# A change to a kernel

A Trainium2 kernel in raw Bass. Each change is traced through the code before it is run; then its result is given, and at the end why.

## The inputs

From the reference program:

~~~python
kernel_name = 'mk_xattn_ffn_d1_seqx_r4_6728f7'
~~~

The reference program's inputs, by name, type and shape:

~~~text
x: float32 [4, 1024, 256]
ctx_1024: float32 [4, 64, 256]
L0_xattn_Wq: float32 [256, 256]
L0_xattn_bq: float32 [256]
L0_xattn_Wk: float32 [256, 256]
L0_xattn_bk: float32 [256]
L0_xattn_Wv: float32 [256, 256]
L0_xattn_bv: float32 [256]
L0_ffn_gate_w: float32 [256, 8]
L0_ffn_w1: float32 [8, 256, 1024]
L0_ffn_w2: float32 [8, 1024, 256]
~~~

## The kernel

This version passes the check below. Parts that the changes do not touch are left out, as marked.

~~~python
from contextlib import ExitStack
import concourse.bass as bass
# ... lines 3 to 9 stand in the diff
ACT = mybir.ActivationFunctionType
AX = mybir.AxisListType
P = 128
EPS = 1e-5
def wait_count(eng, sem, n):
    if isinstance(n, int) and n <= 0:
        return
    eng.wait_ge(sem, n)
def build(nc, x, ctx_in, Wq, bq, Wk, bk, Wv, bv, gate_w, w1, w2, out):
    B, T, C = x.shape
    S = ctx_in.shape[1]
    E, _, H = w1.shape
    CAP = 2 * T // E
    TC = T // P
    NC = B * TC
    KC = C // P
    HC = H // P
    GT = 4
    NG = NC // GT
    GB = TC // GT
    LB = CAP // P
    UB = 2
    NU = B // UB
    NL = UB * LB
    UT = NL * P
    ST = NU * HC
    BITS, RB = 30, 2
    KT = 2 ** RB - 1
    ROUNDS = BITS // RB
    HB = B // 2
    EX = E + 1
    SX = S + EX
    CX = C + EX
    assert KC == 2 and UT == 512 and B * S == 2 * P and NC * E == 256
    xn_dram = nc.dram_tensor("xn_rows", (B * T, C), F32, kind="Internal").ap()
    pr_dram = nc.dram_tensor("prob_rows", (B * T, E), F32, kind="Internal").ap()
# ... lines 46 to 50 left out
    with ExitStack() as stack:
        def sb(name, shape, dt):
            return stack.enter_context(nc.sbuf_tensor(name, shape, dt))
        def sem(name):
            return stack.enter_context(nc.semaphore(name))
        bank = [stack.enter_context(nc.psum_tensor(f"bank{i}", [P, 512], F32)) for i in range(4)]
# ... lines 57 to 72 stand in the diff
        ctx_sb = sb("ctx_sb", [P, KC, C], F32)
        bk_sb = sb("bk_sb", [P, KC], F32)
# ... lines 75 to 79 left out
        wkT = sb("wkT", [P, KC, C], F32)
# ... lines 81 to 83 left out
        qk_bias = sb("qk_bias", [P, B, S], F32)
        v_sb = sb("v_sb", [S, B, CX], F32)
# ... lines 86 to 93 stand in the diff
        score = sb("score", [P, GT, S], F32)
        nmax = sb("nmax", [P, GT], F32)
        prb = sb("prb", [P, GT, S], F32)
        psums = sb("psums", [P, GT], F32)
        prbT = sb("prbT", [S, GT * P], F32)
# ... lines 99 to 103 left out
        ss2 = sb("ss2", [P, NC], F32)
        ve2 = sb("ve2", [P, NC], F32)
        rs2 = sb("rs2", [P, NC], F32)
        nb2 = sb("nb2", [P, NC], F32)
        gmax = sb("gmax", [P, NC], F32)
# ... lines 109 to 127 stand in the diff
        w2raw = sb("w2raw", [P, HC, C], F32)
        w1hi = sb("w1hi", [P, HC, KC, P], F32R)
        w1lo = sb("w1lo", [P, HC, KC, P], F32R)
        w2hi = sb("w2hi", [P, HC, C], F32R)
        w2lo = sb("w2lo", [P, HC, C], F32R)
        xg = [sb(f"xg{g}", [P, NL, C], F32) for g in range(NU)]
        pg = [sb(f"pg{g}", [P, NL, E], F32) for g in range(NU)]
        pcol = [sb(f"pcol{g}", [P, NL], F32) for g in range(NU)]
        xhi = [sb(f"xhi{g}", [P, KC, UT], F32R) for g in range(NU)]
        xlo = [sb(f"xlo{g}", [P, KC, UT], F32R) for g in range(NU)]
# ... lines 138 to 147 left out
        consts = sem("consts")
        bits_set = sem("bits_set")
# ... lines 150 to 159 left out
        stats1 = sem("stats1")
        mean1 = sem("mean1")
        var1 = sem("var1")
        rstd1 = sem("rstd1")
        xc_ready = sem("xc_ready")
        xc_turned = sem("xc_turned")
        xcT_ready = sem("xcT_ready")
        scored = sem("scored")
        score_ready = sem("score_ready")
# ... lines 169 to 176 left out
        squared = sem("squared")
        ve2_ready = sem("ve2_ready")
        rstd2 = sem("rstd2")
# ... lines 180 to 183 left out
        settled = sem("settled")
        xn_stored = sem("xn_stored")
# ... lines 186 to 202 stand in the diff
        sidx_ready = sem("sidx_ready")
        raw_loaded = sem("raw_loaded")
        w1_hi = sem("w1_hi")
        w2_hi = sem("w2_hi")
        first_split = sem("first_split")
# ... lines 208 to 213 stand in the diff
        pcol_ready = sem("pcol_ready")
        ff1_done = sem("ff1_done")
# ... lines 216 to 220 left out
        dve_passed = sem("dve_passed")
        pe_passed = sem("pe_passed")
        pool_passed = sem("pool_passed")
# ... lines 224 to 229 stand in the diff
            for j in range(LAST + 1):
                body(j)
                if j in after:
                    after[j]()
            with eng.Fori(LAST + 1, NG) as j:
# ... lines 235 to 240 stand in the diff
            return x_all[:].rearrange("p b c d -> p (b c) d")[:, bass.ts(g, GT), :]
        def run_experts(eng, body):
# ... lines 243 to 247 left out
        def _(sp):
# ... lines 249 to 252 left out
            sp.dma_start(xcols(0), x_g[:, 0, 0]).then_inc(x_first, 16)
# ... lines 254 to 265 left out
            def step(j):
# ... lines 267 to 274 left out
            sp.wait_ge(soft, 6)
            sp.dma_start(pr_v, prob[:].rearrange("p b c e -> p b (c e)")).then_inc(pr_stored, 16)
# ... lines 277 to 283 left out
            run_experts(sp, load_next)
# ... lines 285 to 321 stand in the diff
                                   ALU.subtract).then_inc(first_split, 1)
            for j in range(HC - 1):
# ... lines 324 to 339 stand in the diff
                    at = bass.IndirectOffsetOnAxis(ap=sidx[:, g * NL + i:g * NL + i + 1], axis=0)
                    pool.indirect_dma_start(out=out_rows, out_offset=at, in_=ysb[g][:, i, :], in_offset=None,
# ... lines 342 to 361 stand in the diff
                pool.sem_inc(settled, 1)
            pool.wait_ge(rows_stored, 16 * NG)
# ... lines 364 to 366 left out
        def _(act):
            act.wait_ge(folded, 1)
            act.activation(ctxT[:].rearrange("p k s -> p (k s)"), bank[0][:], ACT.Copy).then_inc(ctxT_ready, 1)
            def setup():
                act.wait_ge(kv_loaded, 48)
                act.wait_ge(folded, 3)
                act.activation(kT[:, 0], bank[3][:, 0:256], ACT.Identity, bias=bk_sb[:, 0:1]).then_inc(kT0_ready, 1)
# ... lines 374 to 379 left out
                act.activation(wvT[:, :, C:CX], wide[:, 2, 16:16 + KC * EX].rearrange("p (k s) -> p k s", k=KC),
                               ACT.Copy).then_inc(wvT_ready, 1)
                act.activation(bv_ext[:, C:CX], wide[0:1, 2, 64:64 + EX], ACT.Copy).then_inc(wvT_ready, 1)
            def values():
                act.wait_ge(folded, 9)
                act.activation(v_sb[:], wide[0:S, :, 0:CX], ACT.Copy).then_inc(v_ready, 1)
            def step(j):
                if active(j, 1):
                    g = j - 1
                    for k in range(KC):
                        act.wait_ge(xc_turned, KC * g + k + 1)
                        act.activation(xcT[:, k], bank[k][:], ACT.Copy).then_inc(xcT_ready, 1)
                if active(j, 2):
# ... lines 393 to 405 stand in the diff
                    act.wait_ge(extra_ready, 3 * g + 3)
                    m, ss = columns_of(nm2, g), columns_of(ss2, g)
                    for i in range(GT):
                        act.wait_ge(x1_ready, GT * g + i + 1)
                        act.activation(sq[:, i, :], xcols(g)[:, i, :], ACT.Square, bias=m[:, i:i + 1],
                                       accum_out=ss[:, i:i + 1]).then_inc(squared, 1)
# ... lines 412 to 419 left out
            act.wait_ge(soft, 3)
            pr = prob[:].rearrange("p b c e -> p (b c e)")
            act.activation(pr, pr, ACT.Exp).then_inc(gexp, 1)
            act.wait_ge(rows_stored, 16 * NG)
            act.wait_ge(nb2_ready, 1)
            with act.Fori(0, NG) as g:
                m, rs = columns_of(nb2, g), columns_of(rs2, g)
                for i in range(GT):
# ... lines 428 to 433 stand in the diff
                act.activation(w2hi[:, j], w2raw[:, j], ACT.Copy).then_inc(w2_hi, 1)
            act.wait_ge(raw_loaded, 32)
            for j in range(HC):
# ... lines 437 to 445 stand in the diff
                    act.wait_ge(h_split, n - 1)
                act.activation(hraw[s % 2][:], bank[s % 2][:], ACT.Gelu).then_inc(gelu_done, 1)
            def y_rows(g, e):
# ... lines 449 to 452 left out
                for i in range(NL):
                    a = act.activation(ysb[g][:, i, :], bank[4 + 2 * g + i // 2][:, (i % 2) * C:(i % 2 + 1) * C],
# ... lines 455 to 461 stand in the diff
                for s in range(ST):
                    if s in (1, 2):
                        x_part(1, s - 1, 2 * NU * e + 2 + s)
                    if s in (10, 11) and not last:
                        x_part(0, s - 10, 2 * NU * (e + 1) + s - 9)
# ... lines 467 to 484 left out
        @block.tensor
# ... lines 486 to 492 stand in the diff
                    for r in range(2):
                        t = turn(dst[:, k * 256 + r * P:k * 256 + (r + 1) * P], src[:, r, k * P:(k + 1) * P])
# ... lines 495 to 541 left out
            def step(j):
# ... lines 543 to 569 left out
                if active(j, 2):
# ... lines 571 to 574 left out
                    wait_count(pe, x1_ready, GT * g)
                    for i in range(GT):
                        t = pe.matmul(wide[:, i, 0:CX], prbT[:, i * P:(i + 1) * P],
# ... lines 578 to 621 stand in the diff
                if j == 0:
                    pe.wait_ge(x_split, 2 * NU * e + 2 * (g + 1))
# ... lines 624 to 633 left out
            def ff2(s, n, e):
# ... lines 635 to 638 left out
                for i in range(NL):
                    o = bank[4 + 2 * g + i // 2][:, (i % 2) * C:(i % 2 + 1) * C]
                    for m, (hh, w) in enumerate(((hhi, w2hi), (hhi, w2lo), (hlo, w2hi))):
                        t = pe.matmul(o, hh[s % 4][:, i * P:(i + 1) * P], w[:, j, :],
# ... lines 643 to 656 stand in the diff
                for s in range(ST):
                    if s + 2 < ST:
                        ff1(s + 2, ST * e + s + 2, e)
# ... lines 660 to 678 stand in the diff
                dve.wait_ge(folded, 3)
                dve.tensor_scalar(kT[:, 1], wide[:, 3, 0:256], bk_sb[:, 1:2], None, ALU.add).then_inc(kT1_ready, 1)
                dve.wait_ge(folded, 4)
                for k in range(KC):
                    dve.tensor_tensor(qk[:, k, :, S:S + E], gate_sb[:, k].unsqueeze(1).to_broadcast([P, B, E]),
                                      wide[:, 2, 0:E].unsqueeze(1).to_broadcast([P, B, E]),
                                      ALU.subtract).then_inc(gate_ready, 1)
                dve.wait_ge(folded, 7)
                dve.tensor_copy(qk_bias[:].rearrange("p b s -> p (b s)"), wide[:, 1, 0:B * S]).then_inc(qk_bias_ready, 1)
# ... lines 688 to 708 stand in the diff
                    def residual(i):
                        dve.scalar_tensor_tensor(out=xcg[:, i, :], in0=wide[:, i, 0:C], scalar=rinv[:, i:i + 1],
                                                 in1=xcg[:, i, :], op0=ALU.mult, op1=ALU.add).then_inc(x1_ready, 1)
                    dve.wait_ge(attended, g + 1)
                    dve.wait_ge(rinv_ready, g + 1)
                    dve.tensor_tensor(extra_v[:], wide[:, :, C:CX], rinv[:].unsqueeze(2).to_broadcast([P, GT, EX]),
                                      ALU.mult).then_inc(extra_ready, 1)
                    residual(0)
                    dve.wait_ge(extra_ready, 3 * g + 1)
                    dve.tensor_tensor(ex, ex, extra_v[:], ALU.add).then_inc(extra_ready, 1)
                    residual(1)
                    dve.wait_ge(extra_ready, 3 * g + 2)
                    dve.scalar_tensor_tensor(out=columns_of(nm2, g).unsqueeze(2), in0=ex[:, :, E:EX], scalar=-1.0,
                                             in1=columns_of(nm1, g).unsqueeze(2),
# ... lines 723 to 728 stand in the diff
                    dve.wait_ge(rstd1, g + 1)
                    if isinstance(g, int) and g == 0:
# ... lines 731 to 737 stand in the diff
                    dve.tensor_copy(columns_of(extra, g),
                                    bank[2][:, 0:GT * SX].rearrange("p (i s) -> p i s", i=GT)[:, :, S:SX])
                if active(j, 2):
                    g = j - 2
                    dve.wait_ge(exp_done, g + 1)
                    wait_count(dve, x1_ready, GT * g)
                    dve.reciprocal(rinv[:], psums[:]).then_inc(rinv_ready, 1)
                if active(j, 1):
# ... lines 746 to 757 stand in the diff
            dve.tensor_reduce(gmax[:], logits, AX.X, ALU.max).then_inc(soft, 1)
            dve.wait_ge(soft, 2)
            dve.tensor_tensor(pr, logits, gmax[:].unsqueeze(2).to_broadcast([P, NC, E]), ALU.subtract).then_inc(soft, 1)
            dve.wait_ge(gexp, 1)
            dve.tensor_reduce(gsum[:], pr, AX.X, ALU.add).then_inc(soft, 1)
            dve.wait_ge(soft, 4)
# ... lines 764 to 857 stand in the diff
                dve.wait_ge(gelu_done, n + 1)
                dve.tensor_copy(hhi[s % 4][:], hraw[s % 2][:]).then_inc(h_hi, 1)
                dve.wait_ge(h_hi, n + 1)
                dve.tensor_tensor(hlo[s % 4][:], hraw[s % 2][:], hhi[s % 4][:].bitcast(F32),
                                  ALU.subtract).then_inc(h_split, 1)
# ... lines 863 to 876 stand in the diff
                for s in range(ST):
                    if s == 0:
# ... lines 879 to 905 stand in the diff
                        dve.tensor_tensor(w1lo[:, j], w1raw[:, :, bass.ts(j, P)], w1hi[:, j].bitcast(F32),
                                          ALU.subtract).then_inc(w1_split, 1)
                    if s > HC and not last:
                        j = s - HC - 1
                        dve.wait_ge(w2_hi, HC * (e + 1) + j + 1)
                        dve.tensor_tensor(w2lo[:, j], w2raw[:, j], w2hi[:, j].bitcast(F32),
                                          ALU.subtract).then_inc(w2_split, 1)
# ... lines 913 to 932 left out
~~~

## The check

Each version is built for the chip and then run in the instruction-level simulator with its race detector on. The run must end, and the outputs must be finite and agree with the reference within bounds. A version can fail by a data race, a semaphore race, a deadlock, NaN or inf, wrong values, a read of memory that it has not written, or a refusal by the build. The simulator fills memory that was never written with NaN and refuses most reads of bytes that still belong to an earlier tile.

## Change 1, to the kernel above

~~~diff
--- before.py
+++ after.py
@@ -3,7 +3,6 @@
 from concourse import mybir
 F32 = mybir.dt.float32
 F32R = mybir.dt.float32r
-BF16 = mybir.dt.bfloat16
 F16 = mybir.dt.float16
 I32 = mybir.dt.int32
 ALU = mybir.AluOpType
@@ -57,16 +56,17 @@
         wide = stack.enter_context(nc.psum_tensor("wide", [P, 4, 512], F32))
         bank += [wide[:, i] for i in range(4)]
         identf = sb("identf", [P, P], F32)
-        identb = sb("identb", [P, P], BF16)
-        onesb = sb("onesb", [P, P], BF16)
-        before = sb("before", [P, P], BF16)
+        onesb = sb("onesb", [P, P], F16)
+        before = sb("before", [P, P], F16)
         ones_row = sb("ones_row", [1, P], F32)
-        slot_no = sb("slot_no", [P, P], F16)
-        tok_no = sb("tok_no", [P, B, TC, E], F32)
+        slot_no = sb("slot_no", [P, P, TC], F16)
+        tok_no = sb("tok_no", [P, B, E, TC], F16)
+        warm = sb("warm", [P, 1], F32)
+        go_on = sb("go_on", [P, 2, B, E, TC], F16)
         row0 = sb("row0", [P, B * LB], F32)
         neghalf = sb("neghalf", [P, NC], F32)
         inv_c = sb("inv_c", [P, P], F32)
-        cand_off = sb("cand_off", [P, B, KT, E], I32)
+        step_bits = sb("step_bits", [P, ROUNDS, KT + 1, E], I32)
         wk_sb = sb("wk_sb", [P, KC, C], F32)
         wq_sb = sb("wq_sb", [P, KC, C], F32)
         wv_sb = sb("wv_sb", [P, KC, C], F32)
@@ -86,8 +86,8 @@
         x_all = sb("x_all", [P, B, TC, C], F32)
         st1 = sb("st1", [P, GT, 6], F32)
         mv1 = sb("mv1", [P, GT, 2], F32)
-        ve1 = sb("ve1", [P, GT], F32)
-        rs1 = sb("rs1", [P, GT], F32)
+        ve1 = sb("ve1", [P, NC], F32)
+        rs1 = sb("rs1", [P, NC], F32)
         nm1 = sb("nm1", [P, NC], F32)
         xc = sb("xc", [P, GT, C], F32)
         xcT = sb("xcT", [P, KC, GT * P], F32)
@@ -109,19 +109,17 @@
         gsum = sb("gsum", [P, NC], F32)
         prob = sb("prob", [P, B, TC, E], F32)
         floor_ = sb("floor", [P, B, E], F32)
-        cand = sb("cand", [P, B, KT, E], I32)
-        over = sb("over", [P, B, TC, KT * E], BF16)
+        cand = sb("cand", [P, B, KT + 1, E], F32)
+        over = sb("over", [P, B, TC, KT * E], F16)
         reached = sb("reached", [P, B, KT + 1, E], F32)
-        above = sb("above", [P, B, TC, E], BF16)
-        tied = sb("tied", [P, B, TC, E], BF16)
-        pos_a = sb("pos_a", [P, B, TC, E], F32)
-        pos_t = sb("pos_t", [P, B, TC, E], F32)
-        second = sb("second", [P, B, TC, E], F32)
-        slot_of = sb("slot_of", [P, B * TC, E], F32)
-        tok_val = sb("tok_val", [P, B * TC, E, LB], F16)
-        slot_e = sb("slot_e", [P, B * TC], F32)
-        val_e = sb("val_e", [P, B * TC, LB], F16)
-        onehot = sb("onehot", [P, B * TC, P], F16)
+        mask = sb("mask", [P, 2, B, E, TC], F16)
+        upto = sb("upto", [P, 2, B, E, TC], F16)
+        place = sb("place", [P, 2, B, E, TC], F16)
+        slot_any = sb("slot_any", [P, B, E, TC], F16)
+        second = sb("second", [P, B, E, TC], F16)
+        slot_of = sb("slot_of", [P, B, E, TC], F16)
+        tok_val = sb("tok_val", [P, B, E, LB, TC], F16)
+        onehot = sb("onehot", [P, B, P, TC], F16)
         gidx = sb("gidx", [P, B * LB], I32)
         sidx = sb("sidx", [P, B * LB], I32)
         w1raw = sb("w1raw", [P, KC, H], F32)
@@ -186,17 +184,16 @@
         soft = sem("soft")
         gexp = sem("gexp")
         pr_stored = sem("pr_stored")
-        floor_set = sem("floor_set")
-        off_ready = [sem(f"off_ready{h}") for h in range(2)]
+        bits_ready = sem("bits_ready")
         cand_ready = [sem(f"cand_ready{h}") for h in range(2)]
         over_ready = [sem(f"over_ready{h}") for h in range(2)]
         counted = [sem(f"counted{h}") for h in range(2)]
         reached_ready = [sem(f"reached_ready{h}") for h in range(2)]
         floor_ready = [sem(f"floor_ready{h}") for h in range(2)]
         masks = sem("masks")
+        summed = sem("summed")
         ranked = sem("ranked")
         placed = sem("placed")
-        col_ready = sem("col_ready")
         onehot_ready = sem("onehot_ready")
         listed = sem("listed")
         gidx_ready = sem("gidx_ready")
@@ -208,6 +205,7 @@
         w1_split = sem("w1_split")
         w2_split = sem("w2_split")
         gathered = [sem(f"gathered{g}") for g in range(NU)]
+        prob_gathered = [sem(f"prob_gathered{g}") for g in range(NU)]
         xg_turned = sem("xg_turned")
         x_hi = sem("x_hi")
         x_split = sem("x_split")
@@ -224,6 +222,7 @@
         def keep_wait(eng, passed):
             eng.sem_inc(passed, 1)
         LAST = 3
+        N_CONST = 13
         def active(j, stage):
             return not isinstance(j, int) or 0 <= j - stage < NG
         def run_steps(eng, body, after={}):
@@ -235,6 +234,10 @@
                 body(j)
             for j in range(NG, NG + LAST):
                 body(j)
+                if j in after:
+                    after[j]()
+        def counts(h):
+            return bank[h][:, 0:HB * (KT + 1) * E].rearrange("p (b n) -> p b n", b=HB)
         def columns_of(ap, g):
             return ap[:, bass.ts(g, GT)]
         def xcols(g):
@@ -285,37 +288,44 @@
         @block.gpsimd
         def _(pool):
             pool.memset(identf[:], 0.0).then_inc(bits_set, 1)
-            pool.memset(identb[:], 0.0).then_inc(bits_set, 1)
             pool.memset(before[:], 1.0).then_inc(bits_set, 1)
             pool.memset(ones_row[:], 1.0).then_inc(consts, 1)
             pool.memset(inv_c[:], 1.0 / C).then_inc(consts, 1)
             pool.memset(qk[:, :, :, SX - 1:SX], 1.0 / C).then_inc(consts, 1)
             pool.memset(neghalf[:], -0.5).then_inc(consts, 1)
+            pool.memset(go_on[:], 1.0).then_inc(bits_set, 1)
             pool.wait_ge(bits_set, 3)
-            for m in (identf, identb):
-                pool.affine_select(out=m[:], in_=m[:], compare_op=ALU.not_equal, fill=1.0, base=0,
-                                   pattern=[[-1, P]], channel_multiplier=1).then_inc(consts, 1)
+            pool.affine_select(out=identf[:], in_=identf[:], compare_op=ALU.not_equal, fill=1.0, base=0,
+                               pattern=[[-1, P]], channel_multiplier=1).then_inc(consts, 1)
             pool.affine_select(out=before[:], in_=before[:], compare_op=ALU.is_gt, fill=0.0, base=0,
                                pattern=[[1, P]], channel_multiplier=-1).then_inc(consts, 1)
             pool.memset(onesb[:], 1.0).then_inc(consts, 1)
             pool.memset(floor_[:], 0.0).then_inc(consts, 1)
-            pool.iota(cand_off[:], [[0, B], [1, KT], [0, E]], base=1, channel_multiplier=0).then_inc(consts, 1)
-            pool.iota(slot_no[:], [[1, P]], base=1, channel_multiplier=0,
+            pool.memset(go_on[:, :, :, :, 0:1], 0.0).then_inc(consts, 1)
+            pool.iota(step_bits[:], [[0, ROUNDS], [1, KT + 1], [0, E]], base=0, channel_multiplier=0).then_inc(consts, 1)
+            pool.iota(slot_no[:], [[1, P], [0, TC]], base=1, channel_multiplier=0,
                       allow_small_or_imprecise_dtypes=True).then_inc(consts, 1)
-            pool.iota(tok_no[:], [[0, B], [1, TC], [0, E]], base=0, channel_multiplier=TC,
+            pool.iota(tok_no[:], [[0, B * E], [1, TC]], base=0, channel_multiplier=TC,
                       allow_small_or_imprecise_dtypes=True).then_inc(consts, 1)
             pool.iota(row0[:], [[T, B], [0, LB]], base=0, channel_multiplier=0,
                       allow_small_or_imprecise_dtypes=True).then_inc(consts, 1)
-            pool.wait_ge(consts, 4)
+            pool.wait_ge(consts, N_CONST)
             def step(j):
                 if active(j, 0):
                     g = j
+                    wait_count(pool, xc_turned, KC * g)
+                    pool.wait_ge(mean1, g + 1)
+                    pool.tensor_tensor(xc[:], xcols(g), columns_of(nm1, g).unsqueeze(2).to_broadcast([P, GT, C]),
+                                       ALU.add).then_inc(xc_ready, 1)
                     pool.wait_ge(var1, g + 1)
-                    wait_count(pool, score_ready, g)
-                    pool.tensor_tensor(rs1[:], ve1[:], neghalf[:, 0:GT], ALU.pow).then_inc(rstd1, 1)
-            run_steps(pool, step)
-            pool.wait_ge(ve2_ready, 1)
-            pool.tensor_tensor(rs2[:], ve2[:], neghalf[:], ALU.pow).then_inc(rstd2, 1)
+                    pool.tensor_tensor(columns_of(rs1, g), columns_of(ve1, g), neghalf[:, 0:GT],
+                                       ALU.pow).then_inc(rstd1, 1)
+            def factors(lo, hi, n):
+                pool.wait_ge(ve2_ready, n)
+                pool.tensor_tensor(rs2[:, lo:hi], ve2[:, lo:hi], neghalf[:, lo:hi], ALU.pow).then_inc(rstd2, 1)
+            run_steps(pool, step, {NG: lambda: factors(0, NC - 3 * GT, 1), NG + 1: lambda: factors(NC - 3 * GT, NC - 2 * GT, 2),
+                                   NG + 2: lambda: factors(NC - 2 * GT, NC - GT, 3)})
+            factors(NC - GT, NC, 4)
             for j in range(HC):
                 pool.wait_ge(w1_hi, j + 1)
                 pool.tensor_tensor(w1lo[:, j], w1raw[:, :, bass.ts(j, P)], w1hi[:, j].bitcast(F32),
@@ -324,16 +334,15 @@
                 pool.wait_ge(w2_hi, j + 1)
                 pool.tensor_tensor(w2lo[:, j], w2raw[:, j], w2hi[:, j].bitcast(F32),
                                    ALU.subtract).then_inc(first_split, 1)
-            def gather(g, e):
-                keep_wait(pool, pool_passed)
+            def gather_to(dst, rows, g, done):
                 for i in range(NL):
                     at = bass.IndirectOffsetOnAxis(ap=gidx[:, g * NL + i:g * NL + i + 1], axis=0)
-                    pool.indirect_dma_start(out=xg[g][:, i, :], out_offset=None, in_=xn_dram,
-                                            in_offset=at).then_inc(gathered[g], 16)
-                for i in range(NL):
-                    at = bass.IndirectOffsetOnAxis(ap=gidx[:, g * NL + i:g * NL + i + 1], axis=0)
-                    pool.indirect_dma_start(out=pg[g][:, i, :], out_offset=None, in_=pr_dram,
-                                            in_offset=at).then_inc(gathered[g], 16)
+                    pool.indirect_dma_start(out=dst[g][:, i, :], out_offset=None, in_=rows,
+                                            in_offset=at).then_inc(done[g], 16)
+            def gather(g):
+                keep_wait(pool, pool_passed)
+                gather_to(xg, xn_dram, g, gathered)
+                gather_to(pg, pr_dram, g, prob_gathered)
             def scatter(g):
                 keep_wait(pool, pool_passed)
                 for i in range(NL):
@@ -342,20 +351,22 @@
                                             compute_op=ALU.add).then_inc(rows_added, 16)
             pool.wait_ge(xn_stored, 16 * B)
             pool.wait_ge(pr_stored, 16)
-            pool.wait_ge(gidx_ready, 1)
-            gather(0, 0)
-            gather(1, 0)
+            for g in range(NU):
+                pool.wait_ge(gidx_ready, g + 1)
+                gather_to(xg, xn_dram, g, gathered)
+            for g in range(NU):
+                gather_to(pg, pr_dram, g, prob_gathered)
             def expert(e, last):
                 if not last:
-                    pool.wait_ge(gidx_ready, e + 2)
+                    pool.wait_ge(gidx_ready, NU * (e + 2))
                     pool.wait_ge(xg_turned, 2 * NU * e + 4)
-                    gather(0, e + 1)
+                    gather(0)
                 pool.wait_ge(sidx_ready, e + 1)
                 pool.wait_ge(y_ready, 2 * e + 1)
                 scatter(0)
                 if not last:
                     pool.wait_ge(pcol_ready, 2 * e + 2)
-                    gather(1, e + 1)
+                    gather(1)
                 pool.wait_ge(y_ready, 2 * e + 2)
                 scatter(1)
                 pool.wait_ge(rows_added, 16 * NU * NL * (e + 1))
@@ -393,13 +404,6 @@
                     g = j - 2
                     act.wait_ge(prb_turned, g + 1)
                     act.activation(prbT[:], bank[3][0:S, :], ACT.Copy).then_inc(prbT_ready, 1)
-                if active(j, 0):
-                    g = j
-                    act.wait_ge(mean1, g + 1)
-                    m = columns_of(nm1, g)
-                    for i in range(GT):
-                        a = act.activation(xc[:, i, :], xcols(g)[:, i, :], ACT.Identity, bias=m[:, i:i + 1])
-                    a.then_inc(xc_ready, 1)
                 if active(j, 3):
                     g = j - 3
                     wait_count(act, squared, GT * g)
@@ -428,6 +432,7 @@
                     a = act.activation(xcols(g)[:, i, :], xcols(g)[:, i, :], ACT.Identity, bias=m[:, i:i + 1],
                                        scale=rs[:, i:i + 1])
                 a.then_inc(xn2_ready, 1)
+            act.activation(warm[:], neghalf[:, 0:1], ACT.Gelu)
             def w1_part(j, n):
                 act.activation(w1hi[:, j], w1raw[:, :, bass.ts(j, P)], ACT.Copy).then_inc(w1_hi, 1)
             def w2_part(j, n):
@@ -437,9 +442,9 @@
                 w1_part(j, 0)
             for j in range(HC - 1):
                 w2_part(j, 0)
-            def x_part(g, k, n):
+            def x_part(g, k, n, src=2):
                 act.wait_ge(xg_turned, n)
-                act.activation(xhi[g][:, k], bank[2][:], ACT.Copy).then_inc(x_hi, 1)
+                act.activation(xhi[g][:, k], bank[src][:], ACT.Copy).then_inc(x_hi, 1)
             def gelu(s, n):
                 act.wait_ge(ff1_done, n + 1)
                 if not (isinstance(n, int) and n < 2):
@@ -455,7 +460,7 @@
                                        ACT.Copy, scale=pcol[g][:, i:i + 1])
                 a.then_inc(y_ready, 1)
             for k in range(KC):
-                x_part(0, k, k + 1)
+                x_part(0, k, k + 1, 2 - k)
             gelu(0, 0)
             gelu(1, 1)
             def expert(e, last):
@@ -486,7 +491,7 @@
         def _(pe):
             def turn(dst, src, ident=identf):
                 return pe.transpose(dst, src, ident[:])
-            pe.wait_ge(consts, 6)
+            pe.wait_ge(consts, N_CONST)
             pe.wait_ge(kv_loaded, 48)
             for dst, src in ((bank[0], ctx_sb), (bank[1], wk_sb)):
                 for k in range(KC):
@@ -578,44 +583,30 @@
                                       v_sb[:, bass.ds(g // GB, 1), :], start=True, stop=True)
                     t.then_inc(attended, 1)
             run_steps(pe, step, {1: values})
-            pe.wait_ge(consts, 13)
             with pe.Fori(0, ROUNDS) as r:
                 for h in range(2):
                     pe.wait_ge(over_ready[h], r + 1)
                     for c in range(TC):
-                        t = pe.matmul(bank[h][:, 0:HB * KT * E].rearrange("p (b n) -> p b n", b=HB), onesb[:],
+                        t = pe.matmul(counts(h)[:, :, E:], onesb[:],
                                       over[:, h * HB:(h + 1) * HB, c, :], start=(c == 0), stop=(c == TC - 1))
                     t.then_inc(counted[h], 1)
-            pe.wait_ge(masks, 2)
-            def shape4(ap):
-                return ap.rearrange("p (b c e) -> p b c e", b=B, c=TC)
-            def over_all(ap):
-                return ap.unsqueeze(2).to_broadcast([P, B, TC, E])
-            for dst, m in ((bank[2], above), (bank[3], tied)):
-                o = shape4(dst[:, 0:NC * E])
-                for c in range(TC):
-                    pe.matmul(o, before[:], over_all(m[:, :, c, :]), start=(c == 0), stop=False,
-                              skip_group_check=True)
-                if m is tied:
-                    for c in range(TC):
-                        pe.matmul(o, onesb[:], over_all(above[:, :, c, :]), start=False, stop=False,
-                                  skip_group_check=True)
-                for c in range(TC):
-                    t = pe.matmul(o[:, :, c:TC, :], identb[:],
-                                  m[:, :, c, :].unsqueeze(2).to_broadcast([P, B, TC - c, E]),
-                                  start=False, stop=(c == TC - 1), skip_group_check=True)
-                t.then_inc(ranked, 1)
-            def list_batch(b, n):
+            pe.wait_ge(summed, 2)
+            sums = upto[:].rearrange("p m b e c -> p (m b e) c")[:, :, TC - 1]
+            pe.matmul(bank[2][:, 0:2 * B * E], before[:], sums, start=True, stop=False, skip_group_check=True)
+            pe.matmul(bank[2][:, B * E:2 * B * E], onesb[:], sums[:, 0:B * E], start=False, stop=True,
+                      skip_group_check=True).then_inc(ranked, 1)
+            def list_batch(b, e, n):
                 pe.wait_ge(onehot_ready, n)
                 for c in range(TC):
-                    t = pe.matmul(bank[3][:, b * LB:(b + 1) * LB], onehot[:, b * TC + c, :], val_e[:, b * TC + c, :],
+                    t = pe.matmul(bank[3][:, b * LB:(b + 1) * LB], onehot[:, b, :, c],
+                                  tok_val[:, b, bass.ds(e, 1), :, c].rearrange("p e l -> p (e l)"),
                                   start=(c == 0), stop=(c == TC - 1))
                 t.then_inc(listed, 1)
-            def turn_rows(g, k, n, first=False):
-                if not first:
+            def turn_rows(g, k, n, src=None):
+                if src is None:
                     pe.wait_ge(x_split, n)
                 for i in range(NL):
-                    t = turn(bank[2][:, i * P:(i + 1) * P], xg[g][:, i, k * P:(k + 1) * P])
+                    t = turn(bank[src or 2][:, i * P:(i + 1) * P], xg[g][:, i, k * P:(k + 1) * P])
                 t.then_inc(xg_turned, 1)
             def ff1(s, n, e):
                 g, j = s // HC, s % HC
@@ -643,14 +634,11 @@
                                       start=(j == 0 and m == 0 and i % 2 == 0), stop=(j == HC - 1 and m == 2),
                                       skip_group_check=True)
                 t.then_inc(ff2_done, 1)
-            pe.wait_ge(placed, 2)
             for b in range(B):
-                list_batch(b, b + 1)
-            pe.wait_ge(gathered[0], 16 * 2 * NL)
-            pe.wait_ge(ranked, 2)
-            pe.wait_ge(placed, 3)
+                list_batch(b, 0, b + 1)
+            pe.wait_ge(gathered[0], 16 * NL)
             for k in range(KC):
-                turn_rows(0, k, k, first=(k == 0))
+                turn_rows(0, k, k, src=2 - k)
             ff1(0, 0, 0)
             ff1(1, 1, 0)
             def expert(e, last):
@@ -660,19 +648,23 @@
                     elif not last:
                         ff1(s + 2 - ST, ST * e + s + 2, e + 1)
                     if s == 1:
-                        pe.wait_ge(gathered[1], 16 * 2 * NL * (e + 1))
+                        pe.wait_ge(gathered[1], 16 * NL * (e + 1))
                     if s in (1, 2):
                         turn_rows(1, s - 1, 2 * NU * e + 1 + s)
                     if s == 10 and not last:
-                        pe.wait_ge(gathered[0], 16 * 2 * NL * (e + 2))
+                        pe.wait_ge(gathered[0], 16 * NL * (e + 2))
                     if s in (10, 11) and not last:
                         turn_rows(0, s - 10, 2 * NU * (e + 1) + s - 10)
                     if 1 <= s <= B and not last:
-                        list_batch(s - 1, B * (e + 1) + s)
+                        list_batch(s - 1, e + 1, B * (e + 1) + s)
                     ff2(s, ST * e + s, e)
             run_experts(pe, expert)
         @block.vector
         def _(dve):
+            dve.wait_ge(consts, N_CONST)
+            for r in range(ROUNDS):
+                dve.tensor_scalar(step_bits[:, r], step_bits[:, r], BITS - RB * (r + 1), None,
+                                  ALU.logical_shift_left).then_inc(bits_ready, 1)
             dve.wait_ge(folded, 2)
             dve.tensor_copy(wkT[:].rearrange("p k s -> p (k s)"), bank[1][:]).then_inc(wkT_ready, 1)
             def setup():
@@ -688,21 +680,6 @@
             def step(j):
                 if isinstance(j, int) and j < 3:
                     dve.wait_ge((x_first, x_second, x_rest)[j], 16 * (1, 1, B - 1)[j])
-                if active(j, 0):
-                    g = j
-                    wait_count(dve, rstd1, g)
-                    keep_wait(dve, dve_passed)
-                    for i in range(GT):
-                        t = dve.bn_stats(st1[:, i, :], xcols(g)[:, i, :])
-                    t.then_inc(stats1, 1)
-                    dve.wait_ge(stats1, 2 * g + 1)
-                    keep_wait(dve, dve_passed)
-                    for i in range(GT):
-                        t = dve.bn_aggr(mv1[:, i, :], st1[:, i, :])
-                    t.then_inc(stats1, 1)
-                    dve.wait_ge(stats1, 2 * g + 2)
-                    dve.tensor_scalar(columns_of(nm1, g), mv1[:, :, 0], -1.0, None, ALU.mult).then_inc(mean1, 1)
-                    dve.tensor_scalar(ve1[:], mv1[:, :, 1], EPS, None, ALU.add).then_inc(var1, 1)
                 if active(j, 3):
                     g = j - 3
                     xcg, ex = xcols(g), columns_of(extra, g)
@@ -723,6 +700,20 @@
                                              op0=ALU.mult, op1=ALU.add).then_inc(extra_ready, 1)
                     residual(2)
                     residual(3)
+                if active(j, 0):
+                    g = j
+                    keep_wait(dve, dve_passed)
+                    for i in range(GT):
+                        t = dve.bn_stats(st1[:, i, :], xcols(g)[:, i, :])
+                    t.then_inc(stats1, 1)
+                    dve.wait_ge(stats1, 2 * g + 1)
+                    keep_wait(dve, dve_passed)
+                    for i in range(GT):
+                        t = dve.bn_aggr(mv1[:, i, :], st1[:, i, :])
+                    t.then_inc(stats1, 1)
+                    dve.wait_ge(stats1, 2 * g + 2)
+                    dve.tensor_scalar(columns_of(nm1, g), mv1[:, :, 0], -1.0, None, ALU.mult).then_inc(mean1, 1)
+                    dve.tensor_scalar(columns_of(ve1, g), mv1[:, :, 1], EPS, None, ALU.add).then_inc(var1, 1)
                 if active(j, 1):
                     g = j - 1
                     dve.wait_ge(scored, g + 1)
@@ -731,7 +722,7 @@
                         dve.wait_ge(qk_bias_ready, 1)
                     for i in range(GT):
                         t = dve.scalar_tensor_tensor(out=score[:, i, :], in0=bank[2][:, i * SX:i * SX + S],
-                                                     scalar=rs1[:, i:i + 1],
+                                                     scalar=columns_of(rs1, g)[:, i:i + 1],
                                                      in1=qk_bias[:, bass.ds(g // GB, 1), :].rearrange("p b s -> p (b s)"),
                                                      op0=ALU.mult, op1=ALU.add)
                     t.then_inc(score_ready, 1)
@@ -746,12 +737,16 @@
                     g = j - 1
                     dve.wait_ge(score_ready, g + 1)
                     dve.tensor_reduce(nmax[:], score[:], AX.X, ALU.max, negate=True).then_inc(max_ready, 1)
-            run_steps(dve, step, {0: setup})
-            dve.wait_ge(squared, NC)
-            dve.tensor_scalar(ve2[:], ss2[:], 1.0 / C, EPS, ALU.mult, ALU.add).then_inc(ve2_ready, 1)
+            def variances(lo, hi):
+                dve.wait_ge(squared, hi)
+                dve.tensor_scalar(ve2[:, lo:hi], ss2[:, lo:hi], 1.0 / C, EPS, ALU.mult, ALU.add).then_inc(ve2_ready, 1)
+            run_steps(dve, step, {0: setup, NG: lambda: variances(0, NC - 3 * GT),
+                                  NG + 1: lambda: variances(NC - 3 * GT, NC - 2 * GT),
+                                  NG + 2: lambda: variances(NC - 2 * GT, NC - GT)})
+            variances(NC - GT, NC)
             logits = extra[:, :, 0:E]
             pr = prob[:].rearrange("p b c e -> p (b c) e")
-            dve.wait_ge(rstd2, 1)
+            dve.wait_ge(rstd2, 4)
             dve.tensor_tensor(nb2[:], nm2[:], rs2[:], ALU.mult).then_inc(nb2_ready, 1)
             dve.tensor_tensor(logits, logits, rs2[:].unsqueeze(2).to_broadcast([P, NC, E]), ALU.mult).then_inc(soft, 1)
             dve.wait_ge(soft, 1)
@@ -764,94 +759,102 @@
             dve.reciprocal(gmax[:], gsum[:]).then_inc(soft, 1)
             dve.wait_ge(soft, 5)
             dve.tensor_tensor(pr, pr, gmax[:].unsqueeze(2).to_broadcast([P, NC, E]), ALU.mult).then_inc(soft, 1)
-            dve.wait_ge(consts, 13)
             def half(ap, h):
                 return ap[:, h * HB:(h + 1) * HB]
-            for h in range(2):
-                dve.tensor_scalar(half(cand_off, h), half(cand_off, h), BITS - RB, None,
-                                  ALU.logical_shift_left).then_inc(off_ready[h], 1)
-                dve.tensor_copy(half(reached, h)[:, :, KT, :], half(floor_, h)).then_inc(floor_set, 1)
-            dve.wait_ge(soft, 6)
-            def compare(h, n):
-                dve.wait_ge(off_ready[h], n + 1)
-                dve.tensor_tensor(half(cand, h), half(floor_, h).bitcast(I32).unsqueeze(2).to_broadcast([P, HB, KT, E]),
-                                  half(cand_off, h), ALU.bitwise_or).then_inc(cand_ready[h], 1)
+            def try_bits(h, n):
+                full = [P, HB, KT + 1, E]
+                dve.tensor_tensor(half(cand, h).bitcast(I32), half(floor_, h).bitcast(I32).unsqueeze(2).to_broadcast(full),
+                                  step_bits[:, bass.ds(n, 1)].to_broadcast(full), ALU.bitwise_or).then_inc(cand_ready[h], 1)
+            def compare(h, b, n):
                 dve.wait_ge(cand_ready[h], n + 1)
-                for b in range(HB):
-                    t = dve.tensor_tensor(
-                        half(over, h)[:, b].rearrange("p c (k e) -> p c k e", k=KT),
-                        half(prob, h)[:, b].unsqueeze(2).to_broadcast([P, TC, KT, E]),
-                        half(cand, h)[:, b].bitcast(F32).unsqueeze(1).to_broadcast([P, TC, KT, E]), ALU.is_ge)
-                t.then_inc(over_ready[h], 1)
-                dve.tensor_scalar(half(cand_off, h), half(cand_off, h), RB, None,
-                                  ALU.logical_shift_right).then_inc(off_ready[h], 1)
-            def settle(h, n):
+                t = dve.tensor_tensor(
+                    half(over, h)[:, b].rearrange("p c (k e) -> p c k e", k=KT),
+                    half(prob, h)[:, b].unsqueeze(2).to_broadcast([P, TC, KT, E]),
+                    half(cand, h)[:, b, 1:].unsqueeze(1).to_broadcast([P, TC, KT, E]), ALU.is_ge)
+                if b == HB - 1:
+                    t.then_inc(over_ready[h], 1)
+            def keep_reached(h, n):
                 dve.wait_ge(counted[h], n + 1)
-                dve.scalar_tensor_tensor(out=half(reached, h)[:, :, 0:KT, :].rearrange("p b k e -> p b (k e)"),
-                                         in0=bank[h][:, 0:HB * KT * E].rearrange("p (b n) -> p b n", b=HB),
-                                         scalar=float(CAP),
-                                         in1=half(cand, h).bitcast(F32).rearrange("p b k e -> p b (k e)"),
+                dve.scalar_tensor_tensor(out=half(reached, h).rearrange("p b k e -> p b (k e)"), in0=counts(h),
+                                         scalar=float(CAP), in1=half(cand, h).rearrange("p b k e -> p b (k e)"),
                                          op0=ALU.is_ge, op1=ALU.mult).then_inc(reached_ready[h], 1)
+            def raise_floor(h, n):
                 dve.wait_ge(reached_ready[h], n + 1)
                 dve.tensor_reduce(half(floor_, h), half(reached, h).rearrange("p b k e -> p b e k"), AX.X,
                                   ALU.max).then_inc(floor_ready[h], 1)
+            dve.wait_ge(bits_ready, ROUNDS)
+            dve.wait_ge(soft, 6)
+            for h in range(2):
+                dve.memset(counts(h)[:, :, 0:E], float(T))
+            try_bits(0, 0)
+            try_bits(1, 0)
+            for b in range(HB):
+                compare(0, b, 0)
+            for b in range(HB - 1):
+                compare(1, b, 0)
+            def half_round(h, n, n_other):
+                keep_reached(h, n)
+                compare(1 - h, HB - 1, n_other)
+                raise_floor(h, n)
                 dve.wait_ge(floor_ready[h], n + 1)
-            dve.wait_ge(floor_set, 2)
-            compare(0, 0)
-            compare(1, 0)
-            UR = 2
+                try_bits(h, n + 1)
+                for b in range(HB - 1):
+                    compare(h, b, n + 1)
+            UR = 7
+            assert (ROUNDS - 1) % UR == 0
             with dve.Fori(0, (ROUNDS - 1) // UR) as r:
                 for i in range(UR):
-                    for h in range(2):
-                        settle(h, r * UR + i)
-                        dve.tensor_copy(half(reached, h)[:, :, KT, :], half(floor_, h)).then_inc(floor_set, 1)
-                        compare(h, r * UR + i + 1)
+                    half_round(0, r * UR + i, r * UR + i)
+                    half_round(1, r * UR + i, r * UR + i + 1)
+            keep_reached(0, ROUNDS - 1)
+            compare(1, HB - 1, ROUNDS - 1)
+            raise_floor(0, ROUNDS - 1)
+            keep_reached(1, ROUNDS - 1)
+            raise_floor(1, ROUNDS - 1)
             for h in range(2):
-                settle(h, ROUNDS - 1)
-            for b in range(B):
-                f = floor_[:, b].unsqueeze(1).to_broadcast([P, TC, E])
-                t = dve.tensor_tensor(above[:, b], prob[:, b], f, ALU.is_gt)
-            t.then_inc(masks, 1)
-            for b in range(B):
-                f = floor_[:, b].unsqueeze(1).to_broadcast([P, TC, E])
-                t = dve.tensor_tensor(tied[:, b], prob[:, b], f, ALU.is_equal)
-            t.then_inc(masks, 1)
+                dve.wait_ge(floor_ready[h], ROUNDS)
+            for m, op in ((0, ALU.is_gt), (1, ALU.is_equal)):
+                for b in range(B):
+                    t = dve.tensor_tensor(mask[:, m, b], prob[:, b].rearrange("p c e -> p e c"),
+                                          floor_[:, b, :].unsqueeze(2).to_broadcast([P, E, TC]), op)
+                t.then_inc(masks, 1)
             def flat(ap):
-                return ap.rearrange("p b c e -> p (b c e)")
-            dve.wait_ge(masks, 2)
+                return ap.rearrange("p b e c -> p (b e c)")
+            for m in range(2):
+                dve.wait_ge(masks, m + 1)
+                dve.tensor_tensor_scan(flat(upto[:, m]), flat(go_on[:, m]), flat(mask[:, m]), 0.0, ALU.mult,
+                                       ALU.add).then_inc(summed, 1)
+            dve.wait_ge(summed, 2)
             dve.wait_ge(ranked, 1)
-            dve.tensor_tensor(flat(pos_a[:]), bank[2][:, 0:NC * E], flat(above[:]), ALU.mult).then_inc(placed, 1)
-            dve.wait_ge(ranked, 2)
-            dve.tensor_tensor(flat(pos_t[:]), bank[3][:, 0:NC * E], flat(tied[:]), ALU.mult).then_inc(placed, 1)
+            dve.tensor_tensor(place[:].rearrange("p m b e c -> p (m b e) c"), upto[:].rearrange("p m b e c -> p (m b e) c"),
+                              bank[2][:, 0:2 * B * E].unsqueeze(2).to_broadcast([P, 2 * B * E, TC]),
+                              ALU.add).then_inc(placed, 1)
+            dve.wait_ge(placed, 1)
+            dve.tensor_tensor(place[:].rearrange("p m b e c -> p (m b e c)"), place[:].rearrange("p m b e c -> p (m b e c)"),
+                              mask[:].rearrange("p m b e c -> p (m b e c)"), ALU.mult).then_inc(placed, 1)
             dve.wait_ge(placed, 2)
-            dve.tensor_tensor(pos_a[:], pos_a[:], pos_t[:], ALU.add).then_inc(placed, 1)
+            dve.tensor_tensor(flat(slot_any[:]), flat(place[:, 0]), flat(place[:, 1]), ALU.add).then_inc(placed, 1)
             dve.wait_ge(placed, 3)
-            dve.tensor_scalar(second[:], pos_a[:], P + 0.5, None, ALU.is_gt).then_inc(placed, 1)
+            dve.tensor_scalar(flat(second[:]), flat(slot_any[:]), P + 0.5, None, ALU.is_gt).then_inc(placed, 1)
             dve.wait_ge(placed, 4)
-            sl = slot_of[:].rearrange("p n e -> p (n e)")
-            dve.scalar_tensor_tensor(out=sl, in0=flat(second[:]), scalar=-float(P), in1=flat(pos_a[:]),
+            dve.scalar_tensor_tensor(out=flat(slot_of[:]), in0=flat(second[:]), scalar=-float(P), in1=flat(slot_any[:]),
                                      op0=ALU.mult, op1=ALU.add).then_inc(placed, 1)
-            dve.tensor_tensor(pos_t[:], second[:], tok_no[:], ALU.mult).then_inc(placed, 1)
+            tv = tok_val[:].rearrange("p b e l c -> p (b e) l c")
+            tn = tok_no[:].rearrange("p b e c -> p (b e) c")
+            dve.tensor_tensor(tv[:, :, 1, :], second[:].rearrange("p b e c -> p (b e) c"), tn, ALU.mult).then_inc(placed, 1)
             dve.wait_ge(placed, 6)
-            tv = tok_val[:].rearrange("p n e l -> p (n e) l")
-            dve.tensor_copy(tv[:, :, 1], flat(pos_t[:])).then_inc(placed, 1)
-            dve.tensor_tensor(tv[:, :, 0], flat(tok_no[:]), flat(pos_t[:]), ALU.subtract).then_inc(placed, 1)
-            dve.wait_ge(placed, 8)
-            def columns(e, n):
-                dve.tensor_copy(slot_e[:].unsqueeze(2), slot_of[:, :, bass.ds(e, 1)]).then_inc(col_ready, 1)
-                dve.tensor_copy(val_e[:].unsqueeze(2), tok_val[:, :, bass.ds(e, 1), :]).then_inc(col_ready, 1)
-                dve.wait_ge(col_ready, n)
-            def one_hot(b):
-                for c in range(TC):
-                    t = dve.tensor_scalar(onehot[:, b * TC + c, :], slot_no[:], slot_e[:, b * TC + c:b * TC + c + 1],
-                                          None, ALU.is_equal)
-                t.then_inc(onehot_ready, 1)
-            def index_list(n):
-                dve.wait_ge(listed, B * n)
-                dve.tensor_tensor(gidx[:], bank[3][:, 0:B * LB], row0[:], ALU.add).then_inc(gidx_ready, 1)
-            def x_rest_part(g, k, n):
+            dve.tensor_tensor(tv[:, :, 0, :], tn, tv[:, :, 1, :], ALU.subtract).then_inc(placed, 1)
+            dve.wait_ge(placed, 7)
+            def one_hot(b, e):
+                dve.tensor_tensor(onehot[:, b], slot_no[:], slot_of[:, b, bass.ds(e, 1), :].to_broadcast([P, P, TC]),
+                                  ALU.is_equal).then_inc(onehot_ready, 1)
+            def index_list(g, e):
+                dve.wait_ge(listed, B * e + UB * (g + 1))
+                dve.tensor_tensor(gidx[:, g * NL:(g + 1) * NL], bank[3][:, g * NL:(g + 1) * NL],
+                                  row0[:, g * NL:(g + 1) * NL], ALU.add).then_inc(gidx_ready, 1)
+            def x_rest_part(g, k, n, src=2):
                 dve.wait_ge(x_hi, n)
-                dve.tensor_tensor(xlo[g][:, k], bank[2][:], xhi[g][:, k].bitcast(F32), ALU.subtract).then_inc(x_split, 1)
+                dve.tensor_tensor(xlo[g][:, k], bank[src][:], xhi[g][:, k].bitcast(F32), ALU.subtract).then_inc(x_split, 1)
             def prob_column(g, e):
                 dve.tensor_copy(pcol[g][:].unsqueeze(2), pg[g][:, :, bass.ds(e, 1)]).then_inc(pcol_ready, 1)
             def split_h(s, n):
@@ -863,14 +866,14 @@
             dve.wait_ge(first_split, 2 * HC - 1)
             dve.sem_inc(w1_split, HC)
             dve.sem_inc(w2_split, HC - 1)
-            columns(0, 2)
-            for b in range(B):
-                one_hot(b)
-            index_list(1)
+            for g in range(NU):
+                for b in range(g * UB, (g + 1) * UB):
+                    one_hot(b, 0)
+                if g == 1:
+                    index_list(0, 0)
+            index_list(1, 0)
             for k in range(KC):
-                x_rest_part(0, k, k + 1)
-            dve.wait_ge(gathered[0], 16 * 2 * NL)
-            prob_column(0, 0)
+                x_rest_part(0, k, k + 1, 2 - k)
             split_h(0, 0)
             split_h(1, 1)
             def expert(e, last):
@@ -879,27 +882,27 @@
                         dve.wait_ge(w2_hi, HC * (e + 1))
                         dve.tensor_tensor(w2lo[:, HC - 1], w2raw[:, HC - 1], w2hi[:, HC - 1].bitcast(F32),
                                           ALU.subtract).then_inc(w2_split, 1)
-                        if not last:
-                            columns(e + 1, 2 * (e + 2))
                     if s in (1, 2):
                         x_rest_part(1, s - 1, 2 * NU * e + 2 + s)
-                    if s == 2:
-                        dve.wait_ge(gathered[1], 16 * 2 * NL * (e + 1))
+                    if s == 3:
+                        dve.wait_ge(prob_gathered[0], 16 * NL * (e + 1))
+                        prob_column(0, e)
+                    if s == 5:
+                        dve.wait_ge(prob_gathered[1], 16 * NL * (e + 1))
                         prob_column(1, e)
                     if s < B and not last:
-                        one_hot(s)
+                        one_hot(s, e + 1)
                     if s == 4:
                         dve.wait_ge(settled, e + 1)
                         dve.tensor_copy(sidx[:], gidx[:]).then_inc(sidx_ready, 1)
-                    if s == 5 and not last:
+                    if s == 6 and not last:
                         dve.wait_ge(sidx_ready, e + 1)
-                        index_list(e + 2)
+                        for g in range(NU):
+                            index_list(g, e + 1)
                     if s in (10, 11) and not last:
                         x_rest_part(0, s - 10, 2 * NU * (e + 1) + s - 9)
                     if s == 11 and not last:
-                        dve.wait_ge(gathered[0], 16 * 2 * NL * (e + 2))
                         dve.wait_ge(y_ready, 2 * e + 1)
-                        prob_column(0, e + 1)
                     if HC - 1 <= s < 2 * HC - 1 and not last:
                         j = s - (HC - 1)
                         dve.wait_ge(w1_hi, HC * (e + 1) + j + 1)
~~~

### Trace

1. Hunks in order.
- BF16 and `identb` go; `onesb` and `before` become F16.
- `slot_no`, `tok_no`, `onehot`, `tok_val`, `slot_of` and `second` take a `TC`-innermost layout.
- New: `warm`, `go_on`, `step_bits`, `mask`, `upto`, `place`, `slot_any`, `prob_gathered`, `bits_ready`, `summed`.
- `ve1` and `rs1` grow to `NC` columns. `cand` becomes F32 with KT+1 entries.
- `run_steps` calls `after` in the tail. `counts(h)` views bank[h].
- Pool: new constants, computes `xc`, and splits `rs2` into four ranges. Gathers into `xg` and `pg` are separated.
- Activation: loses `xc`, gains `warm`. `x_part` gains a source bank.
- Tensor: counts go to `counts(h)[:, :, E:]`, two rank matmuls to bank[2], lists to bank[3], first turns to banks 2 and 1.
- Vector: stage order, threshold search, scan, `one_hot`, and `index_list` split by unit.

2. Sizes. KC=2 gives C=256. UT=512 gives NL=4, so LB=2 and CAP=256. Banks `4 + 2*g + i//2` within 8 fit NU=2, so B=4 and S=64. CAP=2T/E gives T=128E, so TC=E; NC*E=256 gives TC=E=8. NC=32, NG=8, KT=3, ROUNDS=15, HB=2.

3. Do constants reach 13? Four early memsets, two `affine_select`, `onesb`, `floor_`, the `go_on` column, `step_bits`, `slot_no`, `tok_no` and `row0` make 13. `bits_set` gets identf, before and `go_on`: three, matching its wait. The zero column of `go_on` is written after that wait.

4. Is `xc` safe on Pool? For g the waits are `xc_turned >= 2g` and `mean1 >= g+1`. Group 0 waits only for the mean; group 7 waits for 14 turns. One increment per group replaces one per group. Both inputs are in SBUF, legal for GpSimd. `x_all` arrival is inherited from Vector's load wait through `mean1`.

5. Was the removed `wait_count(dve, rstd1, g)` needed? `ve1` and `rs1` now have separate columns per group. For `mv1`, group g+1's `bn_aggr` follows the wait on `stats1 >= 2(g+1)+1`. That increment comes from a Vector instruction issued behind the old `ve1` read on a strict FIFO engine. For `st1`, the previous aggregate was awaited by `stats1 >= 2g+2`.

6. Does moving stage 3 first deadlock? Vector step j awaits `attended` for group j-3, which Tensor produces in its step j-1. That step needs at most the residuals of group j-4 from Vector step j-1. No cycle appears in printed lines.

7. Tail. Ranges are 0..20, 20..24, 24..28 and 28..32. At j=8 Vector waits `squared >= 20`, made by Activation's step 7. Pool waits 1, 2, 3 and 4 on `ve2_ready`, with identical ranges. `rstd2 >= 4` precedes `nb2`. `warm` reads `neghalf` after `nb2_ready`, which descends from Pool's constants.

8. Threshold search. Shifts are 28, 26, ..., 0 applied to 0..3. Round 0: try both; compare half 0 twice, giving `over_ready[0]=1`; compare half 1, b=0. `half_round(0,0,0)` awaits count 1, finishes half 1 and sets `over_ready[1]=1`, raises floor 0, tries round 1. `half_round(1,0,1)` then finishes half 0 round 1. A middle trip (n=6 to 7) has the same shape; the last is `half_round(1,13,14)`. The closing lines complete half 1 of round 14, so Tensor's 15 trips are all fed. Each rewrite of `over` for h comes after `counted[h]`.

9. Does `start=True` destroy the memset value T in columns 0:E? The PSUM page of the Trainium skill says the flag clears status bits, not data, over the bank. The matmul writes only 24 of 32 columns, so 1024 stays and candidate 0, the old floor, is always kept. The memset is F32 and follows all earlier Activation reads through `squared >= 32`.

10. Ranks. The scan computes state*go_on + mask, restarting where c=0, so `upto` is inclusive and at most 8. `before` is 1 for output partition above input partition. bank[2] holds 64 sums; the second matmul adds the count of larger values to columns 32:64, whose bits are set. Values reach at most 1024, exact in F16. Ties past slot 256 give `slot_of` above 128 and match nothing. The `placed` counts are 1 to 7, matching the waits. Whether the builder restricts an F16 scan output, the Trainium skill does not say.

11. First turns. k=0 uses bank[2], k=1 uses bank[1]. ff1(1) also targets bank[1], but ff1(0) waits `x_split >= 2` first, and each split follows its `x_hi`. Both readers are done.

12. Lists for expert 0. Vector issues `one_hot` for 0 and 1, then for 2 and 3, and then `index_list(0, 0)`. That waits `listed >= B*0 + UB*1 = 2`, and reads `bank[3][:, 0:4]`. Tensor runs `list_batch(b, 0, b + 1)` for b=2 and 3, writing `bank[3][:, 4:6]` and `[:, 6:8]` once `onehot_ready` is 3 and 4. Is there anything to hold batches 2 and 3 away from the read? Tensor's only wait is `onehot_ready`, already incremented by instructions ahead of the read. Vector's wait is met by batch 1. So the read and batch 3's eight matmuls both become ready when `one_hot(3)` ends. The bytes are disjoint, but bank and all four quadrants are the same. The PSUM page states that such a TensorE write and VectorE read collide even at disjoint columns, and asks for guarding by bank. The old code waited for all B lists.

13. Does the same happen inside experts? `index_list(0, e+1)` stands at s=6, while lists end at Tensor's s=4. Vector's `split_h` trips follow later `ff1` outputs, though their exact placement is partly left out. The opening instance does not depend on that.

14. Probability gathers. Counts of 64 per expert match four DMAs. `pg[0]` is rewritten only after `gidx_ready >= 2(e+2)`, incremented at s=6, behind `prob_column` at s=3 and s=5. Those columns also await the gathers before `gidx` is overwritten. pcol_ready order stays 0, 1.

15. Weighing: arithmetic, counters and thresholds appear sound, so wrong values or a hang are unlikely. The unordered pair on bank[3], the Vector read in `index_list(0, 0)` against Tensor's lists for batches 2 and 3, is reached on the first expert and looks likely to overlap in time. The forecast is a report of a PSUM bank conflict there. The remaining doubt is whether disjoint columns are reported.

Verdict before the run: it fails with a data race (chance of passing: 36 in 100).

### Result

The version failed with a data race.

~~~text
PsumBankConflict: PSUM bank conflict (core 0): DVE READ(bank3) and the earlier PE WRITE(bank3) both use PSUM bank 3, partitions 0-31, and nothing orders them: the earlier instruction is PE instruction #500 and engine DVE is only synchronized with PE instructions through #492.
Prior Instruction I-1285 :  PE Matmult out=[dt.float32@bank3_set+4:[[512, 128], [1, 2]]] in=[dt.float16@tok_val_set+263:[[512, 128], [8, 2]], dt.float16@onehot_set+2055:[[4096, 128], [8, 128]]] start_tensor_calc=False stop_tensor_calc=True tile_size=(128, 128) tile_position=(0, 0)  update:S[listed]++1
Current Instruction I-2973 : DVE TensorTensor wait:S[listed]>=2 out=[dt.int32@gidx_set:[[8, 128], [1, 4]]] in=[dt.float32@bank3_set:[[512, 128], [1, 4]], dt.float32@row0_set:[[8, 128], [1, 4]]] op=AluOpType.add  update:S[gidx_ready]++1
~~~

## Trying a fix

Step 12 found it: the DVE TensorTensor is `index_list(0, 0)`, passed at `listed>=2`. PE instruction #500, writing at `bank3_set+4`, ends batch 2 at c=7. DVE is synchronized through #492, eight matmuls earlier, the end of batch 1. The repair below orders batch 2 after that read; step 13's printed wait has the same gap.

~~~diff
--- before.py
+++ after.py
@@ -870,7 +870,5 @@
                 for b in range(g * UB, (g + 1) * UB):
                     one_hot(b, 0)
-                if g == 1:
-                    index_list(0, 0)
-            index_list(1, 0)
+                index_list(g, 0)
             for k in range(KC):
                 x_rest_part(0, k, k + 1, 2 - k)
@@ -898,4 +896,5 @@
                     if s == 6 and not last:
                         dve.wait_ge(sidx_ready, e + 1)
+                        dve.wait_ge(listed, B * (e + 2))
                         for g in range(NU):
                             index_list(g, e + 1)
~~~

Vector now reads unit 0's columns before issuing `one_hot(2, 0)`, whose increment releases batch 2, so no list write can meet that read. Batches 0 and 1 need only two increments, so the new order makes no cycle. Inside experts all four lists are awaited, a count that `index_list(1, e + 1)` already needs. Both units keep separate lists and gathers. The remaining risk is a second fault in the expert loop, which the stopped run never reached. Chance of passing: 83 in 100.

The patched version passed the check.

The run confirms the reordered opening together with the wait on all lists; no run tested the in-loop hunk alone, and the patched version was not run on a chip. The patch cures the opening fault. "the same gap" went too far: the loop's count is partial, but left-out lines may order it, so that wait may be more than needed. Given up: issuing `one_hot(2, 0)` before the first two lists finish.

## Why change 1 failed

The rule that decides the case comes from the PSUM page of the Trainium skill: a TensorE write and a VectorE read in one bank and quadrant need ordering, even at disjoint columns. Before the change, `dve.wait_ge(listed, B * n)` covered all four batches.

A chip is exposed too. The skill page says such overlap raises an error and can return wrong data. Batch 3 likely overlaps the read; not run.

The trace in hindsight. The forecast was right, and step 12 decided it. Step 15's doubt, whether disjoint columns are reported, is settled: they are. Step 13 rested partly on left-out `ff1` and `split_h` lines; the patched version waits for all four lists there, so its run does not show whether the partial wait was safe. Step 10 left open an F16 scan output; the build accepted it.

To carry over. When a wait for all batches is split into waits per unit, check whether later batches still write the PSUM bank and quadrants that the early read uses, with nothing to order the write and the read; disjoint columns do not separate two engines there.
